# A change to a kernel

A Trainium2 kernel in Tile. Each change is traced through the code before it is run; then its result is given, and at the end why.

## The inputs

From the reference program:

~~~python
kernel_name = 'mk_cond_seq_d1_seqx_r2_beb6f3'
def setup_inputs(seed: int=0):
    np.random.seed(seed)
    _w = jnp.asarray
    def _rec_inputs():
        import jax
        import jax.numpy as jnp
        _rk = jax.random.key(seed)
        x = 1.648e-05 + 1 * jax.random.normal(jax.random.fold_in(_rk, 1), (2, 2048, 576), jnp.float32)
        _lenS = 2048 - jax.random.randint(jax.random.fold_in(_rk, 7), (2,), 0, max(1, 2048 // 4) + 1, jnp.int32)
        _lenS2 = 2048 - jax.random.randint(jax.random.fold_in(_rk, 8), (2,), 0, max(1, 2048 // 4) + 1, jnp.int32)
        cond_1152 = 0.00914911 + 1.00357 * jax.random.normal(jax.random.fold_in(_rk, 11), (2, 576), jnp.float32)
        return (x, cond_1152)
    x, cond_1152 = _rec_inputs()
    def _L0_cond_setup():
        import jax, jax.numpy as jnp
        import numpy as np
        HID = 576
        HEADS = 16
        HD = HID // HEADS
        MLP = int(HID * 4.0)
        def _ln(x, eps, gamma=None, beta=None):
            mu = jnp.mean(x, axis=-1, keepdims=True)
            var = jnp.mean(jnp.square(x - mu), axis=-1, keepdims=True)
            y = (x - mu) / jnp.sqrt(var + eps)
            if gamma is not None:
                y = y * gamma + beta
            return y
        key = jax.random.key(seed)
        ks = jax.random.split(key, 12)
        B, N, C = (8, 512, HID)
        s = lambda k, *sh: jax.random.normal(k, sh, dtype=jnp.float32) * 0.02
        return {'x': jax.random.normal(ks[0], (B, N, C), dtype=jnp.float32), 'c': jax.random.normal(ks[1], (B, C), dtype=jnp.float32), 'w_qkv': s(ks[2], C, 3 * C), 'b_qkv': jnp.zeros((3 * C,), jnp.float32), 'w_proj': s(ks[3], C, C), 'b_proj': jnp.zeros((C,), jnp.float32), 'qn_g': jnp.ones((HD,), jnp.float32), 'qn_b': jnp.zeros((HD,), jnp.float32), 'kn_g': jnp.ones((HD,), jnp.float32), 'kn_b': jnp.zeros((HD,), jnp.float32), 'w1': s(ks[4], C, MLP), 'b1': jnp.zeros((MLP,), jnp.float32), 'w2': s(ks[5], MLP, C), 'b2': jnp.zeros((C,), jnp.float32), 'w_ada': s(ks[6], C, 6 * C), 'b_ada': jnp.zeros((6 * C,), jnp.float32)}
    _L0_cond_all = _L0_cond_setup()
    _L0_cond_in = {k: v for k, v in _L0_cond_all.items() if k in ('w_qkv', 'b_qkv', 'w_proj', 'b_proj', 'qn_g', 'qn_b', 'kn_g', 'kn_b', 'w1', 'b1', 'w2', 'b2', 'w_ada', 'b_ada')}
    del _L0_cond_all
    return {'x': x, 'cond_1152': cond_1152, 'L0_cond_w_qkv': _L0_cond_in['w_qkv'], 'L0_cond_b_qkv': _L0_cond_in['b_qkv'], 'L0_cond_w_proj': _L0_cond_in['w_proj'], 'L0_cond_b_proj': _L0_cond_in['b_proj'], 'L0_cond_qn_g': _L0_cond_in['qn_g'], 'L0_cond_qn_b': _L0_cond_in['qn_b'], 'L0_cond_kn_g': _L0_cond_in['kn_g'], 'L0_cond_kn_b': _L0_cond_in['kn_b'], 'L0_cond_w1': _L0_cond_in['w1'], 'L0_cond_b1': _L0_cond_in['b1'], 'L0_cond_w2': _L0_cond_in['w2'], 'L0_cond_b2': _L0_cond_in['b2'], 'L0_cond_w_ada': _L0_cond_in['w_ada'], 'L0_cond_b_ada': _L0_cond_in['b_ada']}
~~~

## The kernel

This version passes the check below. Parts that the changes do not touch are left out, as marked.

~~~python
from contextlib import ExitStack, contextmanager
import concourse.bass as bass
import concourse.tile as tile
from concourse import mybir
from concourse.masks import make_identity
from concourse._compat import with_exitstack
F32 = mybir.dt.float32
F32R = mybir.dt.float32r
I32 = mybir.dt.int32
AF = mybir.ActivationFunctionType
ALU = mybir.AluOpType
AX = mybir.AxisListType
PSUM = bass.MemoryType.PSUM
P = 128
BOUND = 32.0
FULL = 4
NKC = FULL + 1
DIMS = 32
# ... lines 19 to 40 left out
):
    nc = tc.nc
    B, N, C = x.shape
    MLP = w1.shape[1]
    HD = qn_g.shape[0]
    H = C // HD
    NT = N // P
    NPAIR = H // 2
    HALF = C // 2
    BLK = 512
    NBLK = N // BLK
    TPB = BLK // P
# ... lines 53 to 56 left out
    const = ctx.enter_context(tc.tile_pool(name="const", bufs=1))
    dram = ctx.enter_context(tc.tile_pool(name="dram", bufs=1, space=bass.MemoryType.DRAM))
# ... lines 59 to 72 left out
    def opened(name, bufs=1, side="left"):
# ... lines 74 to 91 left out
    def halves(ap):
        return ap.rearrange("p (a f) -> p a f", a=2)
# ... lines 94 to 97 left out
    eps5 = const.tile([P, 1], F32, name="eps5")
# ... lines 99 to 102 left out
    with tc.tile_pool(name="bound", bufs=1, side="right") as bound:
# ... lines 104 to 114 left out
        product = bound.tile([1, 1], F32, name="product")
# ... lines 116 to 138 left out
        ps = bank()[:, :PART]
# ... lines 140 to 165 left out
        ps = ada_rows(was)
        rows = pool.tile([P, 384], F32, name="rows", bufs=1)
# ... lines 168 to 180 left out
        bb = pool.tile([P, 384], F32, name="rows", bufs=1)[:, :PART]
# ... lines 182 to 191 left out
        ps = ada_rows(was)
# ... lines 193 to 203 left out
        st = pool.tile([P, 2, 6], F32, name="st", bufs=2)
        for a in range(2):
            nc.vector.bn_stats(st[:, a, :], xt[:, a * HALF : (a + 1) * HALF])
        mv = pool.tile([P, 2], F32, name="mv", bufs=2)
# ... lines 208 to 210 left out
        rstd = pool.tile([P, 1], F32, name="rstd", bufs=2)
        nc.vector.reciprocal(rstd, std)
        return mv[:, 0:1], rstd
    def rows_normed(pool, xt, repeated=True):
        mean, rstd = rows_measured(pool, xt)
# ... lines 216 to 234 left out
        turned = s_tile()
# ... lines 236 to 258 left out
        st = pool.tile([P, 2, 6], F32, name="st")
        for a in range(2):
            nc.vector.bn_stats(st[:, a, :], xt[:, a * HALF : (a + 1) * HALF])
        mv = pool.tile([P, 2], F32, name="mv")
# ... lines 263 to 265 left out
        rstd = pool.tile([P, 1], F32, name="rstd")
# ... lines 267 to 271 left out
    def transposed(src, tail, apart=False):
        ps = s_tile()
# ... lines 274 to 278 left out
    def modulated(dst, src, which, b, apart=False):
# ... lines 280 to 295 left out
        return dict(bias=mod[:, which, k, b : b + 1], scale=mod[:, which + 1, k, b : b + 1])
    def last_modulated(dst, cols, t1, which, b):
        _, parts, tail = dst
# ... lines 299 to 326 left out
        for part in parts:
            part(outs, stationary, moving, part is parts[0])
    def attention_inputs(b, qk, vt, vv):
        with tc.tile_pool(name=f"a1_{b}", bufs=1) as a1, tc.tile_pool(name=f"a2_{b}", bufs=3) as a2:
# ... lines 331 to 338 left out
                xt = a2.tile([P, C], F32, name="xt")
# ... lines 340 to 365 left out
                sums = a2.tile([P, 2, H], F32, name="sums")
# ... lines 367 to 371 left out
                sq = a2.tile([P, 2, H, HD], F32, name="sq", bufs=2)
                nc.scalar.activation(sq.rearrange("p w h d -> p w (h d)"), qk[:, :, t, :], AF.Square)
                var = a2.tile([P, 2, H], F32, name="var")
                nc.vector.tensor_reduce(var, sq, AX.X, ALU.add)
                nc.scalar.activation(var, var, AF.Sqrt, bias=eps5, scale=1.0 / HD)
                inv = a2.tile([P, 2, H], F32, name="inv")
# ... lines 378 to 387 left out
    def attention(b, qk, vt):
        with tc.tile_pool(name=f"b1_{b}", bufs=1) as b1p, tc.tile_pool(name=f"b2_{b}", bufs=2) as b2p:
# ... lines 390 to 397 left out
            def by_feature(n, p, blk, dst, g):
                st = stage[n, blk % 2]
                src = qk[:, 1 if n == "k" else 0, blk * TPB : (blk + 1) * TPB, p * 2 * HD : (p + 1) * 2 * HD]
                nc.gpsimd.tensor_copy(
                    st[:, :, :, 0:HD], src.rearrange("p t (h d) -> p t h d", d=HD)
                )
                tp = s_tile()[:, 0, :]
                for i in range(TPB):
                    nc.tensor.transpose(
                        tp[:, i * P : (i + 1) * P], st[:, i].rearrange("p h e -> p (h e)"), ident
                    )
                nc.vector.tensor_scalar(dst, tp, gains[g], biases[g], ALU.mult, ALU.add)
# ... lines 410 to 413 left out
                        kts[p] = b2p.tile([P, N], F32, name="kt", bufs=3)
                    by_feature("k", p, i, kts[p][:, i * BLK : (i + 1) * BLK], "k")
                else:
                    qt = b2p.tile([P, BLK], F32, name="qt", bufs=5)
# ... lines 418 to 440 left out
                qt = b2p.tile([P, BLK], F32, name="qs")
# ... lines 442 to 470 left out
                inv = b2p.tile([P, TPB, 2], F32, name="inv")
# ... lines 472 to 506 left out
    def projection(b, qk):
        with tc.tile_pool(name=f"c1_{b}", bufs=1) as c1, tc.tile_pool(name=f"c2_{b}", bufs=3) as c2:
            wp = c1.tile([P, NKC, C], F32, name="wp")
            load_rows(wp, w_proj)
            g1, gb1 = gate_rows(c1, 0, b), gate_rows(c1, 1, b)
            def by_feature(t):
                ott = c2.tile([P, NKC, P], F32, name="ott")
                tail = c2.tile([P, 2, 64], F32, name="tail")
                nc.gpsimd.tensor_copy(
                    tail, qk[:, 0, t, 512:576].unsqueeze(1).to_broadcast([P, 2, 64])
                )
                t4, t1 = transposed(qk[:, 0, t, 0:512], tail.rearrange("p a e -> p (a e)"))
                nc.scalar.copy(ott[:, 0:4, :].rearrange("p k n -> p (k n)"), t4)
                nc.scalar.copy(ott[:, 4, :], t1[:, :P])
                return ott
            ott = by_feature(0)
            for t in range(NT):
                xt = c2.tile([P, C], F32, name="xt")
# ... lines 525 to 614 left out
    def head_rows(first, count=HD):
        at = first
# ... lines 617 to 620 left out
    def block_of_small():
        xs = {}
# ... lines 623 to 628 left out
        held, spare = {}, []
# ... lines 630 to 632 left out
            held["spare"] = outs.tile([P, 11, C], F32, name="spare")
# ... lines 634 to 648 left out
        def not_sooner(there):
            nc.vector.tensor_copy(met, there[0:1, 0:1])
# ... lines 651 to 671 left out
        def rows_chosen(work):
            at = {i: work.tile([P, P], F32, name=f"sel{i}") for i in range(2)}
# ... lines 674 to 692 left out
        def scaled(dst, part, rows, w, of_ends=0):
            gain, bias = (gb_at[rows, of_ends, i, w : w + 1] for i in range(2))
            nc.vector.tensor_scalar(dst, part, gain, bias, ALU.mult, ALU.add)
        def parted(ends, rows, w):
            low, sign = ((low_q, sign_q), (low_k, sign_k))[w]
            n = min(ends.shape[1], BLK)
            for c0 in range(0, ends.shape[1], n):
                part, up, value = ends[rows, c0 : c0 + n], high[rows, :n], ended[rows, :n]
# ... lines 701 to 705 left out
        def take_k(p):
# ... lines 707 to 710 left out
            src = lambda c: slice(c * N // 2, (c + 1) * N // 2)
# ... lines 712 to 718 left out
        def take_k_block(t0, t1):
            c, k0 = divmod(t0 * P, N // 2)
            dst, rows = slice(k0, k0 + (t1 - t0) * P), slice(64 * c, 64 * c + 64)
            rows_taken(nc.sync, km[0], ke[0], (c,), C, lambda c: slice(t0 * P, t1 * P), dst)
            def made():
                scaled(km[0][rows, dst], km[0][rows, dst], rows, 1)
                parted(ke[0][:, dst], rows, 1)
            return made
        def take_q(p, qb):
            i, full = qb % 2, slice(0, P)
            src = lambda c: slice(qb * BLK, (qb + 1) * BLK)
            rows_taken(nc.sync, qm[i], qe[i], range(2), p * 2 * HD, src, slice(0, BLK))
            return [lambda: scaled(qm[i], qm[i], full, 0), lambda: parted(qe[i], full, 0)]
        def last_chunk(dst, w, groups, f):
            src = w[512:576, :].rearrange("p (g a f) -> p g a f", g=groups, a=2)
            for a in range(2):
                nc.sync.dma_start(out=dst[64 * a : 64 * a + 64, :, :], in_=src[:, :, a, :])
        def centred(part):
            heads = part.rearrange("p k (h d) -> p k h d", d=HD)
            sums = xs["pool"].tile([P, FULL, H], F32, name="sums", bufs=1)[: part.shape[0], : part.shape[1], : heads.shape[2]]
# ... lines 739 to 741 left out
        saved = {}
# ... lines 743 to 748 left out
        def first_weights(then):
# ... lines 750 to 767 left out
            def ends_made(w):
                part = slice(w * C, (w + 1) * C)
# ... lines 770 to 772 left out
            sums = pool.tile([P, 4, 2, 3, HALF], F32, name="weight_sums")
            wq4_less = pool.tile([P, 3, HALF], F32R, name="wq4_less")
            raw_less = pool.tile([64, 3, HALF], F32, name="raw_less")
            def block(k, a):
                return wq[:, 2 * k : 2 * k + 2, :].rearrange("p k (w a f) -> p k w a f", w=3, a=2)[:, :, :, a, :]
            def sum_made(i):
                for k in range(2):
                    one, other = (
# ... lines 781 to 786 left out
            def ends_less():
                rows = raw.rearrange("p (w a f) -> p w a f", w=3, a=2)
                nc.vector.tensor_tensor(raw_less, rows[:, :, 1, :], rows[:, :, 0, :], ALU.subtract)
                weight_parts(wq4_less, raw_less)
            def sums_kept():
                saved["sums"] = dram.tile([P, 4, 2, 3, HALF], F32, name="sums_kept")
                saved["less"] = dram.tile([P, 3, HALF], F32, name="less_kept")
# ... lines 794 to 797 left out
            def bias_made():
# ... lines 799 to 802 left out
                saved["bq"] = dram.tile([2 * C], F32, name="bq_kept")
# ... lines 804 to 808 left out
            def kept():
                saved["wq"] = dram.tile([P, FULL, 2 * C], F32, name="wq_kept")
                saved["wq4"] = dram.tile([P, 3 * C], F32, name="wq4_kept")
# ... lines 812 to 825 left out
        def tile_loaded(src, queue):
            xt = xs["tiles"].pop(0)
            xs["tiles"].append(xt)
            queue.dma_start(out=xt[:, :C], in_=src)
            return xt
        def tile_normed(xt):
            return rows_normed(xs["pool"], xt)
        SQ = 32
        def tile_turned(xt, queue):
            rows_normed(xs["pool"], xt, repeated=False)
            return squares_turned(xt, queue)
        def squares_turned(xt, queue, squares=None):
            if squares is None:
                squares = xs["pool"].tile([P, C], F32, name="squares", bufs=xs["squares"])
            nc.vector.transpose(squares, xt[:, :C])
            xs["count"] = xs.get("count", 0) + 1
            turned = dram.tile([C, P], F32, name=f"turned{xs['count']}")
            by_square = turned.rearrange("(k d) (g j) -> g d k j", d=SQ, j=SQ)
            for g in range(P // SQ):
                queue.dma_start(
                    out=by_square[g], in_=squares[g * SQ : (g + 1) * SQ, :].rearrange("p (k j) -> p k j", j=SQ)
                )
            return turned
        def turned_loaded(dst, cols, turned, queue):
            full, parts, _ = dst
            queue.dma_start(out=full[:, :, cols], in_=turned[0:512, :].rearrange("(k p) n -> p k n", p=P))
            for r0 in (0, 64):
                queue.dma_start(out=parts[r0 : r0 + 64, 1, cols].bitcast(F32), in_=turned[512:576, :])
        def turned_modulated(dst, cols, which, b):
            full, parts, _ = dst
            for k in range(FULL):
                part = full[:, k, cols]
                nc.scalar.activation(part, part, AF.Identity, **affine(which, k, b))
            last_modulated(dst, cols, parts[:, 1, cols].bitcast(F32), which, b)
        def input_loaded(turned, queue, pool=None):
            xnt = part_tiles(pool, P, bufs=1) if pool else part_tiles(xs["pool"], P, bufs=3)
            turned_loaded(xnt, slice(0, P), turned, queue)
            return xnt
        def input_modulated(b, xnt):
            turned_modulated(xnt, slice(0, P), 0, b)
            return xnt
        def second_by_feature(rows):
            xnt = part_tiles(xs["pool"], P, bufs=3)
            t4, t1 = transposed(*rows)
            modulated_parts(xnt, slice(0, P), t4, t1[:, :P], 0, 0)
            return xnt
        def first_modulated():
            xnt = part_tiles(xs["pool"], P, bufs=3)
            modulated_parts(xnt, slice(0, P), x_first[:, :512], x_first[:, 512:], 0, 0)
            return xnt
        def inputs(b, weights, making, work, xnts, turned, loaded):
# ... lines 877 to 896 stand in the diff
                nc.vector.reciprocal(inv, var)
                heads = both[t][:, part].rearrange("p (h d) -> p h d", d=HD)
                nc.gpsimd.tensor_tensor(heads, heads, inv.unsqueeze(2).to_broadcast([P, n, HD]), ALU.mult)
            qk_rows["dram"] = dram.tile([2 * C, N], F32, name=f"qk{b}")
            by_square = qk_rows["dram"].rearrange("(k d) (t g j) -> t g d k j", d=SQ, g=P // SQ, j=SQ)
            NSQ = C // SQ
            def by_feature(t, w0=0, w1=2, ready=True, queue=nc.sync):
                begun = [*taken] if ready else []
# ... lines 905 to 911 stand in the diff
                        out=by_square[t, g][:, w0 * NSQ : w1 * NSQ, :],
                        in_=turned_qk[g * SQ : (g + 1) * SQ, part].rearrange("p (k j) -> p k j", j=SQ),
                    )
                for do in begun:
                    do()
                if t == TPB - 1 and w0 == 0:
                    taken.extend(take_q(0, 0))
                if t in key_blocks and w1 == 2:
                    taken.append(take_k_block(*key_blocks[t]))
            def product(w, t, ps=None, steps=(0, 1)):
                ps = ps or s_tile()
                full, parts, _ = xnts[t]
                for a in range(2):
                    f = slice(w * C + a * HALF, w * C + (a + 1) * HALF)
                    out_a = ps[:, a, :HALF]
                    for k in range(FULL) if 0 in steps else ():
                        nc.tensor.matmul(out_a, full[:, k, :], wq[:, k, f], start=k == 0, stop=False)
                    for i in range(2) if 1 in steps else ():
                        nc.tensor.matmul(out_a, parts[:, i, :], wq4[:, f], start=False, stop=i == 1)
                return ps
            def two_steps(w, t):
                ps = product(w, t, None, (0,))
                return product(w, t, ps, (1,))
# ... lines 935 to 943 stand in the diff
                        vv[:, t, :, 0:HD].rearrange("p (a h) d -> p a h d", a=2),
                        ps[:, :, :HALF].rearrange(heads, d=HD),
                        bias.rearrange(heads, d=HD),
                        ALU.add,
                    )
            def begun(t):
                if t + 4 < NT:
                    loaded[t + 4] = tile_loaded(x[b, (t + 4) * P : (t + 5) * P, :], nc.gpsimd)
                if t + 2 < NT and t + 2 not in xnts:
                    xnts[t + 2] = input_loaded(turned.pop(t + 2), nc.gpsimd)
            def turned_ahead(t):
                if t + 3 in loaded:
                    turned[t + 3] = tile_turned(loaded.pop(t + 3), nc.gpsimd)
            def modulated_ahead(t):
                if t + 1 < NT and t + 1 not in modulated:
                    input_modulated(b, xnts[t + 1])
            def bias_rows():
                spread = work.tile([P, 3, 2, HALF], F32R, name="bias_rows")
                ones = work.tile([P, P], F32R, name="ones")
                nc.gpsimd.memset(spread.bitcast(F32), 0.0)
                nc.gpsimd.memset(ones.bitcast(F32), 0.0)
                nc.gpsimd.memset(ones[0:2, :].bitcast(F32), 1.0)
                value, up = ended[0:2, :HALF], high[0:2, :HALF]
                for w in range(3):
                    first, second = (bq[0:2, w * C + a * HALF : w * C + (a + 1) * HALF] for a in range(2))
                    nc.vector.tensor_tensor(value, second, first, ALU.subtract)
                    for a, part in enumerate((first, value)):
                        nc.vector.tensor_scalar(up, part, sign_q[0:2, :], None, ALU.mult)
                        nc.vector.scalar_tensor_tensor(
                            spread[0:2, w, a, :], part, low_q[0:2, :], up.bitcast(F32), ALU.mult, ALU.add
                        )
                return spread, ones
            def seven_products(w, t0, operands):
                sums, less, spread, ones, more = operands
# ... lines 978 to 985 left out
                factors = {
                    1: (a11, by_block(0, 0)),
                    2: (a12, by_block(1, 0)),
                    3: (more[:, 2], by_block(1, 1)),
                    4: (a22, by_sum(3)),
                    5: (more[:, 0], by_sum(0)),
                    6: (more[:, 1], by_sum(1)),
# ... lines 993 to 996 left out
                for group in ((1,), (2, 6), (5, 7), (4, 3)):
                    ps = s_tile()
                    for a, m in enumerate(group):
# ... lines 1000 to 1004 left out
                        if m in (1, 5):
                            nc.tensor.matmul(out[m], ones, spread[:, w, int(m == 5), :], start=False, stop=True)
                        if m in tails:
                            i, w_ = tails[m]
                            for j in range(2):
                                nc.tensor.matmul(out[m], parts[i][:, j, :], w_, start=False, stop=j == 1)
# ... lines 1011 to 1020 stand in the diff
                    two = lambda ap: ap.rearrange("p t (h d) -> p t h d", d=HD)
                single = lambda ap: ap if w < 2 else ap.rearrange("p (h d) -> p h d", d=HD)
                both_t = slice(0, 2)
                spread_over = lambda ap: ap.unsqueeze(1).to_broadcast([P, 2, *ap.shape[1:]])
                tt = nc.vector.tensor_tensor
                return [
                    lambda: tt(dst(both_t, 0), two(out[2, 6]), spread_over(single(one)), ALU.add),
                    lambda: tt(dst(both_t, 1), two(out[5, 7]), spread_over(dst(1, 0)), ALU.add),
# ... lines 1029 to 1035 stand in the diff
                more = work.tile([P, 3, 2, P], F32, name="more", bufs=2)
                tt = nc.gpsimd.tensor_tensor
                tt(more[:, 0], c[:, 0:2, :], c[:, 2:4, :], ALU.add)
                tt(more[:, 1], more[:, 0], a[:, 0:2, :], ALU.subtract)
# ... lines 1040 to 1146 stand in the diff
            if b == 0:
                made, ends_made, bias_made, bias_spread, kept, summed = making
                done, modulated = 3, {0, 1, 2}
                ends_made(2)
                rows = {t: tile_normed(loaded.pop(t)) for t in (1, 2)}
                chosen = rows_chosen(work)
                bias_made()
                v = two_steps(2, 0)
                biased(2, v, 0)
                made(0)
                xnts[1] = second_by_feature(rows[1])
                bias_spread(True)
                v = product(2, 1)
                biased(2, v, 1)
                ends_made(0)
                xnts[2] = second_by_feature(rows[2])
                bias_spread(False)
                v = product(2, 2)
                biased(2, v, 2)
# ... lines 1166 to 1169 left out
                for t in range(done):
                    q = two_steps(0, t) if t == 0 else product(0, t)
# ... lines 1172 to 1229 left out
            taken = key_rows[-2:]
            return taken
        NG = NT // 4
        def attend(b, pool, hooks, key_rows):
# ... lines 1234 to 1265 left out
            def finish(p, qb, ot):
                den = pool.tile([P, BLK], F32, name="den")
                for h in range(2):
                    sums = den_dram[b, p, qb, h, :]
                    nc.sync.dma_start(out=sums.unsqueeze(0), in_=ot[64 * h + HD : 64 * h + HD + 1, :])
                    nc.sync.dma_start(out=den[64 * h : 64 * h + 64, :], in_=sums.partition_broadcast(64))
                def divided():
                    nc.vector.reciprocal(den, den)
                    nc.vector.tensor_tensor(ot, ot, den, ALU.mult)
                    cols = slice(qb * BLK, (qb + 1) * BLK)
                    for h in range(2):
                        for c, row, d, n in head_rows((2 * p + h) * HD):
                            for r in (row,) if c < FULL else (row, row + 64):
                                nc.sync.dma_start(
                                    out=held["qo"][r : r + n, c, cols], in_=ot[64 * h + d : 64 * h + d + n, :]
                                )
# ... lines 1282 to 1284 left out
            for p, qb, g in [*steps, (None, None, None)]:
# ... lines 1286 to 1291 left out
                if g == 1 and qb == 0 and p + 1 < NPAIR:
                    for i, do in enumerate(take_k(p + 1)):
                        later[3 + NG * i].append(do)
                if behind is not None:
# ... lines 1296 to 1302 left out
                    if bg == NG - 1:
                        later[2 if bp == NPAIR - 1 else 3].append(finish(bp, bqb, ot))
                if (p, qb, g) in hooks:
                    due = hooks[p, qb, g]() or []
                    later[1] = due[:1] + later[1]
                    later[2] = due[1:] + later[2]
                later.append([])
                for do in later.pop(0):
                    do()
                behind = (p, qb, g, pts)
            for do in [do for group in later for do in group]:
                do()
        def output_weights(b):
            pool, close = opened("wp", side="right")
            wp = pool.tile([P, FULL, C], F32, name="wp")
            wp4 = pool.tile([P, 1, HALF], F32, name="wp4")
# ... lines 1319 to 1345 stand in the diff
            if t < NT:
                not_sooner(spare[t % 2])
                nc.gpsimd.dma_start(out=spare[t % 2], in_=x[b, t * P : (t + 1) * P, :])
            if t > 0:
                rows = spare[(t - 1) % 2]
                nc.gpsimd.tensor_tensor(rows, rows, spare[2], ALU.add)
                nc.gpsimd.dma_start(out=x1_dram[b, (t - 1) * P : t * P, :], in_=rows)
        def outputs(b, weights, between, scratch, turned_of=lambda t: None):
            wp, wp4, g1, pool = weights
            x1s, to_turn = {}, []
            def residual(t):
                if t < NT:
                    x1s[t] = scratch[t % len(scratch)]
                    nc.gpsimd.dma_start(out=x1s[t], in_=x1_dram[b, t * P : (t + 1) * P, :])
            def evicted(ts):
                for t in ts:
                    product = pool.tile([P, C], F32, name="product", bufs=2)
                    nc.vector.tensor_tensor(halves(product), tiles[t % 4][:, :, :HALF], halves(g1), ALU.mult)
                    products.append((t, product))
            def summed():
                while to_turn:
                    turn, x1, scales = to_turn.pop(0)
                    normed = km[0][:, :C]
                    nc.vector.tensor_scalar(normed, x1, *scales, ALU.subtract, ALU.mult)
                    turn(normed)
                begun = []
                while products:
                    t, product = products.pop(0)
# ... lines 1374 to 1387 left out
            for t0 in range(0, NT, 4):
                tiles, sums = [], []
                for t in range(t0, t0 + 4):
# ... lines 1391 to 1394 left out
                    sums.append((
                        [ps[:, a, :HALF] for a in range(2)],
                        lambda k, a, t=t: held["qo"][:, k, t * P : (t + 1) * P],
                        lambda k, a: wp[:, k, a * HALF : (a + 1) * HALF] if k < FULL else wp4[:, 0, :],
                    ))
                    if t < t0 + 2:
                        whole(*sums[-1], True)
                summed()
                for i, sum_ in enumerate(sums):
# ... lines 1404 to 1407 left out
                whole(*sums[2], False)
                evicted((t0 + 2,))
                placed(t0 + 3)
                whole(*sums[3], False)
# ... lines 1412 to 1414 left out
        xnts, turned, loaded = {0: first_modulated()}, {}, {}
        def row_loaded(t, queue=nc.sync):
            loaded[t] = tile_loaded(x[0, t * P : (t + 1) * P, :], queue)
        weights, close_weights, making = first_weights(row_loaded)
        row_loaded(3, nc.gpsimd)
        for b in range(B):
# ... lines 1421 to 1426 stand in the diff
            close_work()
            close_outs = outs_opened()
            att, close_att = opened("att")
            close_psum()
            close_psum = opened_psum(b=8)
            km[1] = att.tile([P, N // 2], F32, name="km1")
            qm[1] = att.tile([P, BLK], F32, name="qm1")
            opening = {}
            def ada_opened():
                opening["ada"], opening["close"] = opened("ada_later", 2, side="right")
                opening["was"] = ada_weights(opening["ada"], GATES[0])
                opening["gates"] = gate_biases(opening["ada"], GATES[0], GATES[2])
            def ada_gates():
                gates(opening["was"], opening["gates"], *GATES[:2])
                opening["was"] = ada_weights(opening["ada"], LATER[0])
                opening["biases"] = feature_biases(opening["ada"], LATER[0], nc.sync)
            def ada_feature_rows():
                opening["rows"] = feature_rows(opening["ada"], opening["was"], opening["biases"])
            def ada_features():
                features(opening["rows"], LATER[1])
                opening["close"]()
            def output_opened():
                opening["wp"] = output_weights(b)
            hooks = {
                (4, 0, 1): output_opened,
            }
            hooks |= {
# ... lines 1454 to 1470 stand in the diff
                    (1, 0, 2): ada_gates,
                    (2, 0, 2): ada_feature_rows,
                    (2, 0, 3): ada_features,
                }
            with tc.manual_schedule(
                engines={mybir.EngineType.DVE, mybir.EngineType.Pool, mybir.EngineType.Activation}
            ):
                attend(b, att, hooks, left)
            close_att()
            close_psum()
            close_psum = opened_psum(s=4)
# ... lines 1482 to 1496 stand in the diff
        HF = NF // 2
        MH = MLP // 2
        PAIR = 2 * P
        NB = B * NBLK
        NPART = BLK // PAIR
        gelus = [dram.tile([NPART, P, NF, PAIR], F32, name=f"gelu{n}") for n in range(NB)]
        mx, close_mx = opened("mx")
        xnts = [
# ... lines 1505 to 1515 left out
        last_rows = held["spare"][0:64, 7:11, :].rearrange("p (a i) c -> p a (i c)", a=2)
        for i, (k, f) in enumerate(((0, 0), (0, 1), (1, 0), (1, 1))):
            nc.scalar.dma_start(
                out=wb[:, i],
                in_=w1[k * PAIR : (k + 1) * PAIR, f * MH : (f + 1) * MH].rearrange("(k p) f -> p k f", p=P),
# ... lines 1521 to 1568 left out
        ps_m1 = banks.tile([P, 2, PAIR], F32, name="one")
        def token_sums(n):
            a = xnts[n % 2][0]
            a00, a01, a10, a11 = (a[:, 2 * k : 2 * k + 2, t * PAIR : (t + 1) * PAIR] for t in range(2) for k in range(2))
            nc.vector.tensor_tensor(ss[1], a10, a11, ALU.add)
            nc.vector.tensor_tensor(ss[2], ss[1], a00, ALU.subtract)
            nc.vector.tensor_tensor(a10, a00, a10, ALU.subtract)
            nc.vector.tensor_tensor(ss[4], a01, ss[2], ALU.subtract)
        def sums_of(side):
            flat = ps_m[side].rearrange("p b c -> p (b c)")
# ... lines 1579 to 1615 left out
        def gelu_stored(n, f, side):
            cs = css[side]
            flat = ps_m[side].rearrange("p b c -> p (b c)")
# ... lines 1619 to 1628 left out
            for i in range(2):
                part = cs[:, 2 * i : 2 * i + 2, :]
# ... lines 1631 to 1633 left out
        def ahead(job):
            n, f = divmod(job, HF)
            def at(**offsets):
# ... lines 1637 to 1641 left out
            for what, todo in at(turn=-2, read=0, modulate=1, load=-5):
                m, i = todo
                block, cols = xnts[m % 2], slice(i * P, (i + 1) * P)
# ... lines 1645 to 1666 left out
        rows_ahead = {}
        for i in (1, 2):
            nc.vector.memset(xs["tiles"][0][0:1, 0:1], 0.0)
# ... lines 1670 to 1789 left out
def kernel(**inputs):
# ... lines 1791 to 1807 left out
    for name, a in laid_out.items():
        a = _np.ascontiguousarray(a)
        arrays[f"in_{name}_dram"] = a
        args.append(nc.dram_tensor(f"in_{name}_dram", a.shape, _mybir.dt.from_np(a.dtype), kind="ExternalInput").ap())
    args.append(nc.dram_tensor("out_0_dram", given["x"].shape, _mybir.dt.float32, kind="ExternalOutput").ap())
# ... lines 1813 to 1816 left out
~~~

## The check

Each version is built for the chip and then run in the instruction-level simulator with its race detector on. The run must end, and the outputs must be finite and agree with the reference within bounds. A version can fail by a data race, a semaphore race, a deadlock, NaN or inf, wrong values, a read of memory that it has not written, or a refusal by the build. The simulator fills memory that was never written with NaN and refuses most reads of bytes that still belong to an earlier tile. Tile gives a tile its slot at its first write; tiles of one tag take their slots in the order in which the code first writes them, while other ready work may be reordered; a deadlock over slots is found when the kernel is built.

## Change 1, to the kernel above

~~~diff
--- before.py
+++ after.py
@@ -877,20 +877,16 @@
             wq, wq4, bq = weights
             both, squares, taken = {}, {}, []
             key_blocks = {3: (0, 4), 7: (4, 8), 11: (8, 12), NT - 2: (12, 14), NT - 1: (14, NT)}
-            def square_place(t, w0, w1):
-                first = t % 2 if b and w1 - w0 == 1 else w0
-                return slice(first * C, (first + w1 - w0) * C)
             def squared(t, w0=0, w1=2):
-                at = (t, w0) if w0 == 0 and w1 == 2 else (t // 2, w0) if b else (t, w0)
-                if squares.get("t") != at:
-                    squares.update(t=at, sq=work.tile([P, 2 * C], F32, name="sq", bufs=1))
-                part, place = slice(w0 * C, w1 * C), square_place(t, w0, w1)
-                nc.scalar.activation(squares["sq"][:, place], both[t][:, part], AF.Square)
+                if squares.get("t") != (t, w0):
+                    squares.update(t=(t, w0), sq=work.tile([P, 2 * C], F32, name="sq", bufs=1))
+                part = slice(w0 * C, w1 * C)
+                nc.scalar.activation(squares["sq"][:, part], both[t][:, part], AF.Square)
             def head_scale(t, w0=0, w1=2):
                 n, part = (w1 - w0) * H, slice(w0 * C, w1 * C)
                 var = work.tile([P, 2 * H], F32, name="var", bufs=2)[:, :n]
                 nc.vector.tensor_reduce(
-                    var, squares["sq"][:, square_place(t, w0, w1)].rearrange("p (h d) -> p h d", d=HD), AX.X, ALU.add
+                    var, squares["sq"][:, part].rearrange("p (h d) -> p h d", d=HD), AX.X, ALU.add
                 )
                 nc.scalar.activation(var, var, AF.Sqrt, bias=eps5, scale=1.0 / HD)
                 inv = work.tile([P, 2 * H], F32, name="inv", bufs=2)[:, :n]
@@ -905,7 +901,7 @@
                 if ready:
                     taken.clear()
                 part = slice(w0 * C, w1 * C)
-                turned_qk = work.tile([P, 2 * C], F32, name="turned_qk", bufs=3 - b)
+                turned_qk = work.tile([P, 2 * C], F32, name="turned_qk", bufs=3)
                 nc.vector.transpose(turned_qk[:, part], both[t][:, part])
                 for g in range(P // SQ):
                     queue.dma_start(
@@ -935,9 +931,10 @@
             def biased(w, ps, t):
                 bias = halves(bq[:, w * C : (w + 1) * C])
                 if w < 2:
-                    if t not in both:
+                    if b == 0 and t not in both:
                         both[t] = work.tile([P, 2 * C], F32, name="both", bufs=4)
-                    nc.vector.tensor_tensor(halves(both[t][:, w * C : (w + 1) * C]), ps[:, :, :HALF], bias, ALU.add)
+                    rows = both[w, t] if b else both[t][:, w * C : (w + 1) * C]
+                    nc.vector.tensor_tensor(halves(rows), ps[:, :, :HALF], bias, ALU.add)
                 else:
                     heads = "p a (h d) -> p a h d"
                     nc.vector.tensor_tensor(
@@ -1011,10 +1008,9 @@
                 return out
             def combined(w, t0, out):
                 one = work.tile([P, HALF], F32, name="one", bufs=2)
-                nc.scalar.copy(one, out[1])
                 if w < 2:
-                    dst = lambda t, a: pairs[t0][:, t, w * C + a * HALF : w * C + (a + 1) * HALF]
-                    form = "p t f -> p t f"
+                    pair = pairs[w]
+                    dst = lambda t, a: pair[:, t, a * HALF : (a + 1) * HALF]
                     two = lambda ap: ap
                 else:
                     dst = lambda t, a: vv[:, t0 : t0 + 2, a * H // 2 : (a + 1) * H // 2, 0:HD][:, t]
@@ -1029,7 +1025,7 @@
                     lambda: tt(dst(1, 0), dst(1, 1), single(out[4]), ALU.subtract),
                     lambda: tt(dst(1, 1), dst(1, 1), single(out[5]), ALU.add),
                     lambda: tt(dst(0, 1), dst(0, 1), single(out[3]), ALU.add),
-                ]
+                ], lambda: nc.scalar.copy(one, out[1])
             pairs = {}
             def token_sums(t0):
                 a, c = xnts[t0][0], xnts[t0 + 1][0]
@@ -1040,107 +1036,130 @@
                 tt(c[:, 0:2, :], a[:, 0:2, :], c[:, 0:2, :], ALU.subtract)
                 tt(more[:, 2], a[:, 2:4, :], more[:, 1], ALU.subtract)
                 return more
-            def row_begun(t):
-                if t < NT:
-                    loaded[t] = tile_loaded(x[b, t * P : (t + 1) * P, :], nc.gpsimd)
             def features_begun(t):
-                if t < NT:
+                if t < NT and t not in xnts:
                     xnts[t] = input_loaded(turned.pop(t), nc.gpsimd, work if t % 4 == 3 else None)
-            def turn_begun(t):
-                if t < NT:
-                    turned[t] = tile_turned(loaded.pop(t), nc.gpsimd)
+            def pair_opened(w, t0):
+                pairs[w] = work.tile([P, 2, C], F32, name="pair", bufs=4)
+                both.update({(w, t0 + t): pairs[w][:, t, :] for t in range(2)})
+            def flat(w):
+                return pairs[w].rearrange("p t f -> p (t f)")
+            def finishing(w, t0):
+                pair = flat(w)
+                n = 2 * H
+                held_ = {}
+                def squares_made():
+                    held_["sq"] = work.tile([P, 2 * C], F32, name="sq", bufs=1)
+                    nc.scalar.activation(held_["sq"], pair, AF.Square)
+                def summed_up():
+                    var = held_["var"] = work.tile([P, n], F32, name="var", bufs=2)
+                    nc.vector.tensor_reduce(var, held_["sq"].rearrange("p (h d) -> p h d", d=HD), AX.X, ALU.add)
+                def rooted():
+                    nc.scalar.activation(held_["var"], held_["var"], AF.Sqrt, bias=eps5, scale=1.0 / HD)
+                def divided():
+                    inv = work.tile([P, n], F32, name="inv", bufs=2)
+                    nc.vector.reciprocal(inv, held_["var"])
+                    heads = pair.rearrange("p (h d) -> p h d", d=HD)
+                    nc.gpsimd.tensor_tensor(heads, heads, inv.unsqueeze(2).to_broadcast([P, n, HD]), ALU.mult)
+                def turned_out():
+                    turned_qk = work.tile([P, 2 * C], F32, name="turned_qk", bufs=2)
+                    nc.vector.transpose(turned_qk, pair)
+                    for t in range(2):
+                        for g in range(P // SQ):
+                            (nc.gpsimd if 2 * t + g == 5 else nc.sync).dma_start(
+                                out=by_square[t0 + t, g][:, w * NSQ : (w + 1) * NSQ, :],
+                                in_=turned_qk[g * SQ : (g + 1) * SQ, t * C : (t + 1) * C].rearrange(
+                                    "p (k j) -> p k j", j=SQ
+                                ),
+                            )
+                    if w == 1:
+                        if t0 % 4 == 2 and t0 < NT - 2:
+                            taken.append(take_k_block(t0 - 2, t0 + 2))
+                        elif t0 >= NT - 4:
+                            taken.append(take_k_block(t0, t0 + 2))
+                    elif t0 == TPB - 2:
+                        taken.extend(take_q(0, 0))
+                return squares_made, summed_up, rooted, divided, turned_out
+            def rows_made():
+                while taken:
+                    taken.pop(0)()
             def in_pairs():
                 sums = work.tile([P, 4, 2, 3, HALF], F32, name="weight_sums")
                 less = work.tile([P, 3, HALF], F32R, name="wq4_less")
-                nc.sync.dma_start(out=sums, in_=saved["sums"])
                 nc.sync.dma_start(out=less.bitcast(F32), in_=saved["less"])
-                row_begun(4)
-                row_begun(5)
-                pairs[0] = work.tile([P, 2, 2 * C], F32, name="pair", bufs=2)
-                both.update((t, pairs[0][:, t, :]) for t in range(2))
-                for t in range(2):
-                    input_modulated(b, xnts[t + 1])
-                    features_begun(t + 2) if t + 2 not in xnts else None
-                    q, k = product(0, t), product(1, t)
-                    biased(0, q, t)
-                    turn_begun(t + 3)
-                    biased(1, k, t)
-                    if t == 1:
-                        turn_begun(5)
-                        row_begun(6)
-                        row_begun(7)
-                    if t > 0:
-                        head_scale(t - 1)
-                    v = product(2, t)
-                    biased(2, v, t)
-                    squared(t)
-                    if t == 0:
-                        spread, ones = bias_rows()
+                for w in (1, 0, 2):
+                    nc.sync.dma_start(out=sums[:, :, :, w, :], in_=saved["sums"][:, :, :, w, :])
+                spread, ones = bias_rows()
+                for w in (1, 0):
+                    pair_opened(w, 0)
+                features_begun(3)
+                k = product(1, 0)
+                biased(1, k, 0)
+                input_modulated(b, xnts[2])
+                q = product(0, 0)
+                biased(0, q, 0)
+                v = product(2, 0)
+                biased(2, v, 0)
+                k = product(1, 1)
+                biased(1, k, 1)
                 input_modulated(b, xnts[3])
                 more = token_sums(2)
+                ks, kr, kq, kd, kt = finishing(1, 0)
+                ks(), kr(), kq(), kd()
+                q = product(0, 1)
+                biased(0, q, 1)
+                qs, qr, qq, qd, qt = finishing(0, 0)
+                qs(), qr(), qq()
+                kt()
+                qd()
+                v = product(2, 1)
+                biased(2, v, 1)
+                rest = [qt]
                 for t0 in range(2, NT, 2):
                     last = t0 == NT - 2
                     operands = sums, less, spread, ones, more
-                    pairs[t0] = work.tile([P, 2, 2 * C], F32, name="pair", bufs=2)
                     for t in range(2):
-                        both[t0 + t] = pairs[t0][:, t, :]
                         features_begun(t0 + 2 + t)
-                    out = seven_products(1, t0, operands)
-                    do = combined(1, t0, out)
-                    if t0 == 2:
-                        head_scale(1)
-                    turn_begun(t0 + 4)
+                    pair_opened(1, t0)
+                    do, copied = combined(1, t0, seven_products(1, t0, operands))
+                    copied()
+                    for step in rest:
+                        step()
                     do[0]()
-                    by_feature(t0 - 2, ready=not last)
                     do[1]()
-                    by_feature(t0 - 1, ready=not last)
                     do[2](), do[3](), do[4]()
+                    ks, kr, kq, kd, kt = finishing(1, t0)
+                    ks()
+                    pair_opened(0, t0)
+                    do, copied = combined(0, t0, seven_products(0, t0, operands))
+                    copied()
+                    kr(), kq()
+                    do[0]()
+                    kd()
                     if not last:
                         for t in range(2):
                             input_modulated(b, xnts[t0 + 2 + t])
-                    if last:
-                        squared(t0, 1, 2)
-                        squared(t0 + 1, 1, 2)
-                    out = seven_products(0, t0, operands)
-                    do = combined(0, t0, out)
+                        more = token_sums(t0 + 2)
+                    do[1]()
+                    kt()
+                    do[2](), do[3](), do[4]()
+                    qs, qr, qq, qd, qt = finishing(0, t0)
+                    qs()
+                    do, copied = combined(2, t0, seven_products(2, t0, operands))
+                    copied()
+                    qr(), qq()
+                    do[0]()
+                    qd()
+                    do[1]()
                     if not last:
-                        more = token_sums(t0 + 2)
-                        turn_begun(t0 + 5)
-                        row_begun(t0 + 6)
-                        row_begun(t0 + 7)
-                        for i in range(5):
-                            do[i]()
-                        squared(t0)
-                        out = seven_products(2, t0, operands)
-                        do = combined(2, t0, out)
-                        do[0]()
-                        do[1]()
-                        head_scale(t0)
-                        squared(t0 + 1)
-                        do[2](), do[3](), do[4]()
-                        head_scale(t0 + 1)
+                        rows_made()
+                        rest = [*do[2:], qt]
                         continue
-                    head_scale(t0, 1, 2)
-                    do[0]()
-                    head_scale(t0 + 1, 1, 2)
-                    do[1]()
-                    by_feature(t0, 1, 2, ready=False)
-                    do[2](), do[3](), do[4]()
-                    by_feature(t0 + 1, 1, 2, ready=False, queue=nc.gpsimd)
-                    for t in range(2):
-                        squared(t0 + t, 0, 1)
                     key_rows = [*taken]
                     for ready in key_rows[:-2]:
                         ready()
-                    out = seven_products(2, t0, operands)
-                    do = combined(2, t0, out)
-                    head_scale(t0, 0, 1)
-                    do[0]()
-                    head_scale(t0 + 1, 0, 1)
-                    do[1]()
-                    by_feature(t0, 0, 1, ready=False)
+                    qt()
                     do[2](), do[3](), do[4]()
-                    by_feature(t0 + 1, 0, 1, ready=False)
                     return key_rows[-2:]
             modulated = {0}
             done = 0
@@ -1319,27 +1338,27 @@
             nc.sync.dma_start(out=wp, in_=w_proj[0:512, :].rearrange("(k p) f -> p k f", p=P))
             last_chunk(wp4, w_proj, 1, HALF)
             return (wp, wp4, gate_rows(pool, 0, b), pool), close
-        def rows_begun(tiles):
-            st = xs["pool"].tile([P, 2, 6], F32, name="st", bufs=2)
-            mv = xs["pool"].tile([P, len(tiles), 2], F32, name="mvs", bufs=1)
-            rstd = xs["pool"].tile([P, len(tiles)], F32, name="rstds", bufs=1)
-            def load(i):
-                xt, src, _ = tiles[i]
-                not_sooner(xt)
-                nc.gpsimd.dma_start(out=xt, in_=src)
-            def measure(i):
+        def rows_ahead(src):
+            mv = xs["pool"].tile([P, NT, 2], F32, name="mvs", bufs=1)
+            rstd = xs["pool"].tile([P, NT], F32, name="rstds", bufs=1)
+            rows = lambda t: spare[3 + t % 4]
+            def load(t):
+                not_sooner(rows(t))
+                nc.gpsimd.dma_start(out=rows(t), in_=src(t))
+            def measure(t):
+                st = xs["pool"].tile([P, 2, 6], F32, name="st", bufs=2)
                 for a in range(2):
-                    nc.vector.bn_stats(st[:, a, :], tiles[i][0][:, a * HALF : (a + 1) * HALF])
-                nc.vector.bn_aggr(mv[:, i, :], st.rearrange("p a s -> p (a s)"))
-            def turn():
+                    nc.vector.bn_stats(st[:, a, :], rows(t)[:, a * HALF : (a + 1) * HALF])
+                nc.vector.bn_aggr(mv[:, t, :], st.rearrange("p a s -> p (a s)"))
+            def root():
                 nc.scalar.activation(rstd, mv[:, :, 1], AF.Sqrt, bias=eps6)
                 nc.vector.reciprocal(rstd, rstd)
-                turned = []
-                for i, (xt, _, squares) in enumerate(tiles):
-                    nc.vector.tensor_scalar(xt, xt, mv[:, i, 0:1], rstd[:, i : i + 1], ALU.subtract, ALU.mult)
-                    turned.append(squares_turned(xt, (nc.scalar, nc.sync, nc.gpsimd)[i % 3], squares))
-                return turned
-            return load, measure, turn
+            def turn(t):
+                nc.vector.tensor_scalar(
+                    rows(t), rows(t), mv[:, t, 0:1], rstd[:, t : t + 1], ALU.subtract, ALU.mult
+                )
+                return squares_turned(rows(t), nc.gpsimd, spare[7 + t % 4])
+            return load, measure, root, turn
         def residual_begun(b, t):
             if t == 0:
                 nc.gpsimd.dma_start(out=spare[2], in_=gate_dram[1, b, :].partition_broadcast(P))
@@ -1421,6 +1440,7 @@
             work, close_work = opened("work", side="right")
             with tc.manual_schedule(
                 engines={mybir.EngineType.DVE, mybir.EngineType.SP, mybir.EngineType.Pool}
+                | ({mybir.EngineType.Activation} if b else set())
             ):
                 left = inputs(b, weights, making, work, xnts, turned, loaded)
             close_weights()
@@ -1454,17 +1474,20 @@
                 (3 + t // NBLK, t % NBLK, 3): lambda t=t: residual_begun(b, t) for t in range(NT + 1)
             }
             if b + 1 < B:
-                begun = [(spare[5 + t], x[b + 1, t * P : (t + 1) * P, :], spare[8 + t]) for t in range(3)]
-                def rows_opened():
-                    opening["begun"] = rows_begun(begun)
-                    for i in range(len(begun)):
-                        opening["begun"][0](i)
-                def rows_turned():
-                    opening["turned"] = opening["begun"][2]()
-                hooks |= {(7, 1, 1): rows_opened, (None, None, None): rows_turned}
-                hooks |= {
-                    (7, 2, (0, 1, 3)[i]): lambda i=i: opening["begun"][1](i) for i in range(len(begun))
-                }
+                opening["turned"] = {}
+                load, measure, root, turn = rows_ahead(lambda t: x[b + 1, t * P : (t + 1) * P, :])
+                def turned_early(t):
+                    opening["turned"][t] = turn(t)
+                def also(block, g, do):
+                    at = (*divmod(block, NBLK), g)
+                    before = hooks.get(at)
+                    hooks[at] = (lambda: (before(), do())[0]) if before else do
+                for t in range(NT):
+                    also(3 + t // 2, t % 2, lambda t=t: load(t))
+                    also(4 + t // 2, 1 + t % 2, lambda t=t: measure(t))
+                    also(14 + t, 0, lambda t=t: load(t))
+                    also(14 + t, 1, lambda t=t: turned_early(t))
+                also(13, 0, root)
             if b == 0:
                 hooks |= {
                     (0, 2, 1): ada_opened,
@@ -1482,15 +1505,14 @@
             wp, close_wp = opening["wp"]
             if b + 1 < B:
                 weights, close_weights, making = kept_weights()
-                xnts = {t: input_loaded(opening["turned"][t], nc.sync) for t in range(2)}
-                turned, loaded = {2: opening["turned"][2]}, {}
+                turned, loaded = opening["turned"], {}
+                xnts = {t: input_loaded(turned.pop(t), nc.sync) for t in range(3)}
                 first = []
                 def turned_of(t):
                     squares = spare[8 + t % 3]
                     return (lambda x1: first.append(squares_turned(x1, nc.gpsimd, squares))) if t <= TPB else None
                 with tc.manual_schedule(engines={mybir.EngineType.DVE}):
-                    outputs(b, wp, {12: [lambda: input_modulated(b + 1, xnts[0])]}, spare[:8], turned_of)
-                loaded[3] = tile_loaded(x[b + 1, 3 * P : 4 * P, :], nc.gpsimd)
+                    outputs(b, wp, {12 + t: [lambda t=t: input_modulated(b + 1, xnts[t])] for t in range(2)}, spare[:8], turned_of)
                 close_wp()
                 close_outs()
         close_kv()
~~~

### Trace

1. The hunks in order.
- `squared`/`head_scale`: `square_place` is dropped, and tag `sq` is indexed by `part`.
- `by_feature`: `turned_qk` has bufs=3.
- `biased`: for b=1 the destination is `both[w, t]`.
- `combined`: one `pair` tile per w, and the ScalarE copy is returned apart.
- `in_pairs` is rewritten: new `finishing`, `pair_opened`, `rows_made`, tag `pair` with bufs=4.
- `rows_begun` becomes `rows_ahead`: statistics `mvs` [P,16,2] and `rstds` [P,16] in `xs["pool"]`, rows in `spare[3..6]`, squares in `spare[7..10]`.
- Activation joins the manual schedule for b=1.
- Hooks: `also` inserts load, measure, root and turn for all 16 tiles.
- The hand-over gives three `xnts`, and the rest stay in `turned`.

2. Constants: N=2048, C=576, H=16, HD=36, NT=16, NBLK=4, NPAIR=8, NG=4, B=2, C/32=18.

3. `squared`, b=0. `square_place` gave `first = w0` when b is 0, so the slice was already `w0*C`. The identity is kept. With b=1, `by_feature`, `squared` and `head_scale` are no longer called from `in_pairs`, which now uses `finishing`. Nothing moves for b=0, and `turned_qk` stays at 3 there.

4. `biased`, b=1. Does `both[w, t]` exist before its read? `for w in (1, 0): pair_opened(w, 0)` fills (1,0),(1,1),(0,0),(0,1) ahead of `biased(1, k, 0)`. w=2 takes the else arm. The key is present.

5. Pair contents. The `pair` tile is [P,2,576], and `flat` gives 1152 = 32 heads of 36, with n = 2*H = 32, so `var` and `inv` match. `turned_qk` is [P,1152]; the half `t*C:(t+1)*C` has 18 squares, and the destination is `w*NSQ:(w+1)*NSQ` with NSQ=18. Shapes agree. In bytes, old pair was 2*2*1152*4 = 18432 and new is 4*2*576*4 = 18432.

6. Closures over `pairs[w]`: `combined` binds `pair = pairs[w]` and `finishing` binds `pair = flat(w)`, both at call time. The next pair's tile therefore cannot leak into the deferred `rest = [*do[2:], qt]`. At t0=4, `pair_opened(1, 4)` precedes those steps, but `qt` still holds the old w=0 tile. Four slots hold (1,0),(0,0),(1,2),(0,2), and (1,4) waits for the reader of (1,0), issued at `kt()` before the loop. No cycle.

7. PSUM in the deferred steps. Four groups per `seven_products` and `s=4` slots. At the v to k turn, v's group {1} is released by `copied`, {2,6} by `do[0]`. Groups {5,7} and {4,3} wait for `do[2..4]`, which sit on VectorE behind nothing that needs the late groups: `copied()` of the new k needs only out[1]. PE can supply group one after v's out[1] is read. It proceeds.

8. Features, b=1. xnts 0,1,2 fill the three slots, and `features_begun(3)` uses the `work` tile. At t0=2, tile 4 takes slot 0, whose last reader `product(2, 0)` is earlier; tile 5 takes slot 1 after `product(2, 1)`. At t0=4, tile 6 takes slot 2 after `seven_products(2, 2, …)`. These close. xnts[1] is modulated by the `12 + t` hooks of `outputs`, and xnts[2], xnts[3] before their first product.

9. Now the hooks of b=0, computed per t.
- Load pass: blocks 3..10, g=t%2.
- Measure: block 4+t//2, g=1+t%2, so measure(0) at (1,0,1), measure(1) at (1,0,2), measure(2) at (1,1,1), measure(8) at (2,0,1), measure(9) at (2,0,2), measure(15) at block 11, g=2 = (2,3,2).
- Root: block 13 g=0 = (3,1,0).
- Turns: blocks 14..29, g=1, last (7,1,1).
Buffers: load(4) at block 5 g=0 follows measure(0) at block 4 g=1, so spare[3] reuse is in step. Residual hooks at g=3 touch spare[0..2]. Turned squares index 7 + t%4 ends at 10, inside the 11 rows.

10. `also` composes with an earlier hook: `before = hooks.get(at)`. At (4,0,1), block 16 g=1, `output_opened` is joined with turned_early(2). Is a hook added later also joined? The next statement is
`if b == 0: hooks |= {(0, 2, 1): ada_opened, … (1, 0, 2): ada_gates, (2, 0, 2): ada_feature_rows, (2, 0, 3): ada_features}`.
It comes after the `also` loop, and `|=` on a dict replaces values. b=0 satisfies both `b + 1 < B` and `b == 0`. Key (1,0,2) already holds measure(1), and key (2,0,2) already holds measure(9). Both are replaced and never run. (0,2,1) is block 2, which is free, and (2,0,3) has g=3, which is free.

11. Can those measurements arise elsewhere? `measure` is called only from `also(4 + t // 2, 1 + t % 2, …)`. The lookup in `attend` is `hooks[p, qb, g]()`, one value per key. So `bn_aggr(mv[:, 1, :], …)` and `bn_aggr(mv[:, 9, :], …)` are never issued. No memset of `mvs` appears, and the tile is created with bufs=1 in `rows_ahead`.

12. `root` at (3,1,0) runs `nc.scalar.activation(rstd, mv[:, :, 1], AF.Sqrt, bias=eps6)`. It reads all 16 columns, columns 1 and 9 included, whose bytes no instruction of this tile wrote. If the region was never used they are the NaN fill; if an earlier tile lay there, its bytes are still that tile's. Later `turn(1)` and `turn(9)` use `mv[:, t, 0:1]`, equally unwritten, and would carry it into the rows of the second batch. The old code measured at (7,2,·), away from the ada keys, so the loss is new.

13. Remaining places. The `mvs` and `rstds` growth is about a hundred bytes per partition; the whole total cannot be formed. `less` and `sums` load by w slices, and all three w are loaded before the first `seven_products`. `rows_made` leaves no key callback before its write: `take_k_block(0, 4)` is appended in kt at t0=2, after both pairs 0 and 2 are turned out. At t0=14, `key_rows[-2:]` are the entries (12,14) and (14,16), as before. `qt` there appends nothing, since t0 is not 2.

14. Weighing. The `inputs` rewrite for b=1 shows no fault above and runs after batch 0's attention. The lost measurements are certain on every schedule and are met during attention of b=0, at `root`. The forecast is a read of unwritten statistics columns. The rival label is NaN, if the simulator lets the fill through to the Sqrt and stops on its value; the defect itself is the read of bytes never written.

Verdict before the run: it reads memory that it has not written, or goes out of bounds (chance of passing: 3 in 100).

### Result

The version read memory that it had not written, or went out of bounds.

~~~text
RuntimeError: Attempt to read data for sbuf tensor mvs_1816 (id: 277) accessed memory that's potentially conflicting with
  - neg_80 (line 108, id: 11)
~~~

## Trying a fix

Steps 10 to 12 found this fault: `mvs_1816` (id 277) is read where columns 1 and 9 keep bytes of `neg_80` (line 108, id 11). The ada entries must be in `hooks` before `also` joins them. No other printed `|=` follows the joins.

~~~diff
--- before.py
+++ after.py
@@ -1474,4 +1474,11 @@
                 (3 + t // NBLK, t % NBLK, 3): lambda t=t: residual_begun(b, t) for t in range(NT + 1)
             }
+            if b == 0:
+                hooks |= {
+                    (0, 2, 1): ada_opened,
+                    (1, 0, 2): ada_gates,
+                    (2, 0, 2): ada_feature_rows,
+                    (2, 0, 3): ada_features,
+                }
             if b + 1 < B:
                 opening["turned"] = {}
@@ -1489,11 +1496,4 @@
                     also(14 + t, 1, lambda t=t: turned_early(t))
                 also(13, 0, root)
-            if b == 0:
-                hooks |= {
-                    (0, 2, 1): ada_opened,
-                    (1, 0, 2): ada_gates,
-                    (2, 0, 2): ada_feature_rows,
-                    (2, 0, 3): ada_features,
-                }
             with tc.manual_schedule(
                 engines={mybir.EngineType.DVE, mybir.EngineType.Pool, mybir.EngineType.Activation}
~~~

`also` now finds `ada_gates` and `ada_feature_rows` and runs `measure(1)` and `measure(9)` after them, so all 16 columns are written before `root`. No tag or slot is added. The rewritten second batch may hide a fault: contrary to step 13, `rows_made` at t0=12 already runs the (12, 14) callback, so `key_rows` ends with one entry, which looks harmless. The unprinted lookup of `between` key 13 is a further risk. Chance of passing: 77 in 100.

The patched version passed the check.

The pass confirms the cause: with the ada entries stored first, the joined hooks write all 16 columns before `root`. The patch cures the fault (not run on a chip), adds no order beyond the program order of the joined hooks, and gives up nothing of the change. That one entry in `key_rows` is harmless rests on left-out lines of `attend`, and the worry over `between` key 13 on left-out lines of `outputs`; the run met no fault from either. The message names `neg_80` but no column, so it does not show that both columns kept that tile's bytes.

## Why change 1 failed

Python's dict union replaces the value of a key that is already there, as the code shows. The simulator refuses most reads of bytes that still belong to an earlier tile. Before the change, the statistics hooks had keys apart from the ada keys, so the late union lost nothing. By the code a chip would be harmed too (not run): tiles 1 and 9 of batch 1 would be normalised by `mv[:, t, 0:1]` and `rstd` made from stale bytes.

The trace in hindsight. The verdict was right. Step 10 decided it, by computing both colliding keys and seeing that `|=` comes after the loop; steps 11 and 12 carried it to `root`.

Step 13 has false parts. "`less` and `sums` load by w slices": `less` is loaded by one whole DMA, only `sums` by w. "`key_rows[-2:]` are the entries (12,14) and (14,16), as before": at t0=12 `rows_made()` already pops and runs (12,14), so only (14,16) is left, as the forecast of the try noted. "about a hundred bytes": the unpadded growth is 192 - 36 = 156.

Some of the bytes turned out to be an earlier tile's, the second case of step 12's alternative. Steps 6 to 8 on slots and PSUM are borne out for the simulator by the patched version, which keeps those lines; step 8 also rests on `part_tiles`, left out.

To carry over. When callbacks are added to a dict keyed by schedule position, compute every key and look for later updates, such as `|=` or a plain assignment, that replace rather than compose, then confirm that each column of a tile read whole still has its writer.
